# A change to a kernel

A Trainium2 kernel in raw Bass. Each change is traced through the code before it is run; then its result is given, and at the end why.

## The inputs

From the reference program:

~~~python
kernel_name = 'mk_prb_d1_jaxref_r8_7be27f'
_drawn_inputs = setup_inputs
def setup_inputs(seed: int=0):
    np.random.seed(seed)
    _w = jnp.asarray
    def _L0_attn_setup():
        import jax, jax.numpy as jnp
        import numpy as np
        N, L, D_IN, H, HD, D_OUT = (4, 256, 128, 16, 64, 128)
        DIM = H * HD
        key = jax.random.key(seed)
        ks = jax.random.split(key, 5)
        s_in = 1.0 / np.sqrt(D_IN)
        s_d = 1.0 / np.sqrt(DIM)
        return {'data': jax.random.normal(ks[0], (N, L, D_IN), jnp.float32), 'W_qkv': jax.random.uniform(ks[1], (D_IN, 3 * DIM), jnp.float32, -s_in, s_in), 'b_qkv': jax.random.uniform(ks[2], (3 * DIM,), jnp.float32, -s_in, s_in), 'W_out': jax.random.uniform(ks[3], (DIM, D_OUT), jnp.float32, -s_d, s_d), 'b_out': jax.random.uniform(ks[4], (D_OUT,), jnp.float32, -s_d, s_d)}
    _L0_attn_in = _L0_attn_setup()
    def _L0_ffn_setup():
        import jax, jax.numpy as jnp
        import numpy as np
        from jax import lax
        T, B, I, M, O = (32, 64, 128, 128, 128)
        def _xavier(key, shape):
            fan_out, fan_in = shape
            limit = float(np.sqrt(6.0 / (fan_in + fan_out)))
            return jax.random.uniform(key, shape, jnp.float32, -limit, limit)
        key = jax.random.key(seed)
        ks = jax.random.split(key, 9)
        x = jax.random.normal(ks[0], (T, B, I), jnp.float32)
        return {'x': x, 'wf': _xavier(ks[1], (M, I)), 'uf': _xavier(ks[2], (M, M)), 'bf': jnp.zeros((M,), jnp.float32), 'wi': _xavier(ks[3], (M, I)), 'ui': _xavier(ks[4], (M, M)), 'bi': jnp.zeros((M,), jnp.float32), 'wc': _xavier(ks[5], (M, I)), 'uc': _xavier(ks[6], (M, M)), 'bc': jnp.zeros((M,), jnp.float32), 'wo': _xavier(ks[7], (O, I)), 'uo': _xavier(ks[8], (O, M)), 'bo': jnp.zeros((O,), jnp.float32), 'in_c': jnp.zeros((M,), jnp.float32)}
    _L0_ffn_in = _L0_ffn_setup()
    _d = {'L0_attn_data': _L0_attn_in['data'], 'L0_attn_W_qkv': _L0_attn_in['W_qkv'], 'L0_attn_b_qkv': _L0_attn_in['b_qkv'], 'L0_attn_W_out': _L0_attn_in['W_out'], 'L0_attn_b_out': _L0_attn_in['b_out'], 'L0_ffn_wf': _L0_ffn_in['wf'], 'L0_ffn_uf': _L0_ffn_in['uf'], 'L0_ffn_bf': _L0_ffn_in['bf'], 'L0_ffn_wi': _L0_ffn_in['wi'], 'L0_ffn_ui': _L0_ffn_in['ui'], 'L0_ffn_bi': _L0_ffn_in['bi'], 'L0_ffn_wc': _L0_ffn_in['wc'], 'L0_ffn_uc': _L0_ffn_in['uc'], 'L0_ffn_bc': _L0_ffn_in['bc'], 'L0_ffn_wo': _L0_ffn_in['wo'], 'L0_ffn_uo': _L0_ffn_in['uo'], 'L0_ffn_bo': _L0_ffn_in['bo'], 'L0_ffn_in_c': _L0_ffn_in['in_c']}
    _x0 = _d['L0_attn_data']
    _d['L0_attn_data'] = jax.random.normal(jax.random.fold_in(jax.random.key(seed), 1), (8, 512, 128), dtype=_x0.dtype)
    del _x0
    return _d
def setup_inputs(seed=0):
    import zlib
    import numpy as np
    out = dict(_drawn_inputs(seed))
    spreads = {'L0_ffn_bf': (0.0, 0.736),
     'L0_ffn_bi': (0.0, 0.698),
     'L0_ffn_bc': (0.0, 0.1),
     'L0_ffn_bo': (0.0, 0.1),
     'L0_ffn_in_c': (0.0, 0.8)}
    factors = {'L0_attn_W_qkv': 3.775, 'L0_attn_b_out': 3.666}
    for name, (base, spread) in spreads.items():
        noise = np.random.default_rng([zlib.crc32(name.encode()), seed]).standard_normal(out[name].shape)
        drawn = base * np.exp(spread * noise) if base else spread * noise
        out[name] = jnp.asarray(drawn.astype(out[name].dtype))
    for name, factor in factors.items():
        out[name] = (out[name] * factor).astype(out[name].dtype)
    return out
~~~

## The kernel

This version passes the check below. Parts that the changes do not touch are left out, as marked.

~~~python
import concourse.bass as bass
from concourse import mybir
from contextlib import ExitStack
def build_block(nc, data, W_qkv, b_qkv, W_out, b_out, wf, uf, bf, wi, ui, bi, wc, uc, bc, wo, uo, bo, in_c, out):
    f32 = mybir.dt.float32
    f32r = mybir.dt.float32r
    ALU = mybir.AluOpType
    ACT = mybir.ActivationFunctionType
    AX = mybir.AxisListType
    P = 128
    N, L, D = data.shape
    DIM = W_qkv.shape[1] // 3
    PAIRS = DIM // P
    HD = P // 2
    TB = L // P
# ... lines 16 to 18 left out
    STRETCHES = PAIRS // 2
    BIASES = 3 * PAIRS + 6
    B_V, B_OUT, B_F, B_I, B_C, B_O, IN_C = 2 * PAIRS, 3 * PAIRS, 25, 26, 27, 28, 29
# ... lines 22 to 27 left out
    with ctx:
# ... lines 29 to 34 left out
        bcol = sb("bcol", [P, 32])
        bhalf = sb("bhalf", [P, 2])
        bfin = sb("bfin", [P, 1])
        probs = sb("probs", [P, 2, 2, TB, L])
        XH = sb("XH", [P, N, L], f32r)
        XL = sb("XL", [P, N, L], f32r)
        WH = sb("WH", [P, 3 * DIM], f32r)
        WL = sb("WL", [P, 3 * DIM], f32r)
        WO = sb("WO", [P, PAIRS, D])
        VALL = sb("VALL", [P, TB, DIM])
        XSH = sb("XSH", [P, L], f32r)
        XSL = sb("XSL", [P, L], f32r)
# ... lines 47 to 59 left out
        AT = sb("AT", [P, PAIRS, L])
        OT = sb("OT", [P, L])
        TG = sb("TG", [P, L])
        RES = sb("RES", [P, TB, D])
# ... lines 64 to 68 left out
        TM = sb("TM", [4 * TB, P])
        epst = sb("epst", [P, 1])
        spare = sb("spare", [P, 2])
        stats = sb("stats", [P, N, TB, 6])
        std = sb("std", [P, N, TB])
        mv = sb("mv", [P, N, TB, 2])
        rstd = sb("rstd", [P, N, TB])
        x_all = AT[:, :, :].rearrange("p n (b d) -> p n b d", d=D)
        W_raw = probs[:, 0, :, :, :].rearrange("p a b l -> p (a b l)")[:, 0:3 * DIM]
        w_raw = probs[:, 1, 0, 0:2, :].rearrange("p b (w i) -> p (b w) i", w=4)
        brow = probs[0:32, 1, 0, 2, 0:P]
        gw_half = [probs[:, 1, 1, k, :].rearrange("p (w m) -> p w m", m=P) for k in range(2)]
        state, tf, tg = OT[:, :], RES[:, :, :].rearrange("p b d -> p (b d)"), TG[:, :]
        st = ctx.enter_context(nc.psum_tensor("st", [P, 2, 2, L], f32))
# ... lines 83 to 89 stand in the diff
        value_banks = [pv[:, :], misc[:, :]]
        GATES = (0, 2, 1)
        gate_banks = [pv[:, :], mx[:, 1, :], misc[:, :]]
        x_bank = mx[:, 0, :]
        w_banks = [pv[:, :], misc[:, :]]
        passed_sp = sem("passed_sp")
        ld_x0 = sem("ld_x0")
        ld_b, ld_w, ld_wo = sem("ld_b"), sem("ld_w"), sem("ld_wo")
        ld_x = [sem("ld_x12"), sem("ld_x34"), sem("ld_x57")]
        ld_W = [sem("ld_Wq"), sem("ld_Wk"), sem("ld_Wv")]
        id0, id1, ones_set, pads_set, pads_nm, eps_set = sem("id0"), sem("id1"), sem("ones_set"), sem("pads_set"), sem("pads_nm"), sem("eps_set")
        bias_tr, bias_col, bias_half, bias_fold, bias_fin = (sem("bias_tr"), sem("bias_col"), sem("bias_half"),
                                                             sem("bias_fold"), sem("bias_fin"))
        gw_tr, gw_raw, gw_hi, gw_lo = sem("gw_tr"), sem("gw_raw"), sem("gw_hi"), sem("gw_lo")
# ... lines 104 to 107 left out
        wh_done, wl_done = sem("wh_done"), [sem("wl_q"), sem("wl_k"), sem("wl_v")]
# ... lines 109 to 112 left out
        q_done, k_done, v_done, den_done, o_done, tr_done = (
            sem("q_done"), sem("k_done"), sem("v_done"), sem("den_done"), sem("o_done"), sem("tr_done"))
        st_done, mx_done, pv_done = sem("st_done"), sem("mx_done"), sem("pv_done")
        v_evac, q_hi, k_hi, exp_done, pv_evac, o_evac = (
            sem("v_evac"), sem("q_hi"), sem("k_hi"), sem("exp_done"),
# ... lines 118 to 130 left out
        def unnormalised(first, s):
            return AT[:, s % PAIRS, :] if first or s % PAIRS >= 2 else PV2[:, s % PAIRS, :]
# ... lines 133 to 141 left out
        def _(sp):
# ... lines 143 to 149 left out
            sp.dma_start(WO[:, :, :], Wo_v).then_inc(ld_wo, 16)
            sp.dma_start(x_all[:, 3:5, :, :], data_t[:, 3:5, :, :]).then_inc(ld_x[1], 16)
            sp.dma_start(x_all[:, 5:N, :, :], data_t[:, 5:N, :, :]).then_inc(ld_x[2], 16)
            def stage_x(n):
                sp.wait_ge(xl_done, n + 1 if isinstance(n, int) else N)
                sp.dma_start(XSH[:, :].bitcast(f32), XH[:, n, :].bitcast(f32)).then_inc(d_xs, 16)
                sp.dma_start(XSL[:, :].bitcast(f32), XL[:, n, :].bitcast(f32)).then_inc(d_xs, 16)
# ... lines 157 to 163 left out
            def place_max(n, j):
                sp.wait_ge(tm_done, STRETCHES * n + j + 1)
                sp.sem_inc(passed_sp, 1)
                for h in range(2):
                    sp.dma_start(MROW[AUX[h], :, :].bitcast(f32).rearrange("p a (b j) -> p (a b) j", j=P),
                                 TM[2 * TB * h:2 * TB * h + 2 * TB, :]).then_inc(d_m, 16)
            def place_first(a, copied, landed):
                sp.wait_ge(copied, 1)
                for h in range(2):
                    sp.dma_start(MROW[AUX[h], a, :].bitcast(f32).rearrange("p (b j) -> p b j", j=P),
                                 TM[2 * TB * h + TB * a:2 * TB * h + TB * (a + 1), :]).then_inc(landed, 16)
# ... lines 175 to 178 left out
            def step(n, first, last):
                for j in range(STRETCHES):
# ... lines 181 to 185 left out
                    if j == 1 and not last:
                        sp.wait_ge(v_done, 8 * n + 8)
                        sp.wait_ge(q_done, 8 * n + 8)
# ... lines 189 to 206 left out
        def _(pool):
# ... lines 208 to 220 left out
            def lo_weights(i):
                pool.wait_ge(wh_done, i + 1)
                nc.gpsimd.tensor_tensor(WL[:, i * DIM:(i + 1) * DIM], W_raw[:, i * DIM:(i + 1) * DIM],
                                        WH[:, i * DIM:(i + 1) * DIM], ALU.subtract).then_inc(wl_done[i], 1)
            def standardise(n):
                pool.wait_ge(rstd_done, 2 if n < 3 else 3)
                for b in range(TB):
                    nc.gpsimd.tensor_scalar(x_all[:, n, b, :], x_all[:, n, b, :], mv[:, n, b, 0:1], rstd[:, n, b:b + 1],
                                            ALU.subtract, ALU.mult).then_inc(xn_done, 1)
            def lo_gates(k):
                pool.wait_ge(gw_raw, k + 1)
                pool.wait_ge(gw_hi, k + 1)
                nc.gpsimd.tensor_tensor(gwL[:, 4 * k:4 * k + 4, :], gw_half[k], gwH[:, 4 * k:4 * k + 4, :],
# ... lines 234 to 242 stand in the diff
                if not first and s % PAIRS == 0:
                    pool.wait_ge(o_done, n)
                nc.gpsimd.tensor_tensor(AT[:, s % PAIRS, :], unnormalised(first, s), RD[:, s % 2, :],
                                        ALU.mult).then_inc(norm_done, 1)
            def first_sum(n, j, t, s, first):
                pool.wait_ge(exp_done, 4 * t + 2)
                if first:
                    wait(pool, den_done, t - 1)
                else:
                    pool.wait_ge(four_done, fours(n, j) - 1)
                e = probs[:, s % 2, :, :, :]
                nc.gpsimd.tensor_tensor(PSUMK[:, s % 2, :, :], e[:, :, 0, :], e[:, :, 1, :], ALU.add).then_inc(sum_part, 1)
            def second_sum(t, s):
                pool.wait_ge(exp_done, 4 * t + 3)
                pool.wait_ge(sum_part, 2 * t + 1)
                nc.gpsimd.tensor_tensor(PSUMK[:, s % 2, :, :], PSUMK[:, s % 2, :, :], probs[:, s % 2, :, 2, :],
                                        ALU.add).then_inc(sum_part, 1)
            def third_sum(t, s):
                pool.wait_ge(exp_done, 4 * t + 4)
                pool.wait_ge(sum_part, 2 * t + 2)
                nc.gpsimd.tensor_tensor(PSUMK[:, s % 2, :, :], PSUMK[:, s % 2, :, :], probs[:, s % 2, :, 3, :],
                                        ALU.add).then_inc(sum_done, 1)
            def step(n, first, last):
                for j in range(STRETCHES):
# ... lines 267 to 269 left out
                    for k in range(2):
# ... lines 271 to 273 left out
                        if first and s + k + 2 < N:
                            standardise(s + k + 2)
# ... lines 276 to 280 left out
                    elif not first:
# ... lines 282 to 285 left out
        def _(act):
            act.dma_start(brow[0:3 * PAIRS, :], b_qkv.rearrange("(c r) -> c r", r=P)).then_inc(ld_b, 16)
            for i, v in enumerate((b_out, bf, bi, bc, bo, in_c)):
                act.dma_start(brow[B_OUT + i:B_OUT + i + 1, :], v.rearrange("(a r) -> a r", a=1)).then_inc(ld_b, 16)
            act.wait_ge(eps_set, 1)
            nc.scalar.activation(spare[:, 0:1], epst[:, :], ACT.Sqrt)
            def deviation(n0, n1):
                act.wait_ge(bn_done, TB * n1)
                nc.scalar.activation(std[:, n0:n1, :], mv[:, n0:n1, :, 1], ACT.Sqrt, bias=epst[:, :]).then_inc(std_done, 1)
            def hi_x(n):
                act.wait_ge(xt_done, n + 1)
                nc.scalar.copy(XH[:, n, :], x_bank).then_inc(xh_done, 1)
            def hi_weights(i):
                act.wait_ge(ld_W[i], 16)
                nc.scalar.copy(WH[:, i * DIM:(i + 1) * DIM], W_raw[:, i * DIM:(i + 1) * DIM]).then_inc(wh_done, 1)
            def tanh_gate(s, k):
                g = GATES[k]
                act.wait_ge(gate_done, 3 * s + k + 1)
                nc.scalar.activation(tg if g == 2 else gate_banks[k], gate_banks[k], ACT.Tanh,
                                     bias=bcol[:, B_C:B_C + 1] if g == 2 else bhalf[:, g:g + 1],
                                     scale=1.0 if g == 2 else 0.5).then_inc(t_done, 1)
            def hi_state(step, source=misc[:, :]):
                act.wait_ge(state_done, step + 1)
                nc.scalar.copy(DH[:, :], source).then_inc(state_hi, 1)
            def keep_state(s):
                act.wait_ge(state_done, s + 2)
                nc.scalar.copy(state, misc[:, :]).then_inc(state_kept, 1)
            def tanh_h(n):
                act.wait_ge(h_done, n + 1)
                nc.scalar.activation(OT[:, :], misc[:, :], ACT.Tanh, bias=bcol[:, B_O:B_O + 1]).then_inc(ht_done, 1)
            def hi_q(t, s, source):
                act.wait_ge(q_done, t + 1)
                wait(act, st_done, 4 * t - 12)
                nc.scalar.activation(QH[:, s % 4, :], source, ACT.Identity,
                                     bias=bcol[:, s % PAIRS:s % PAIRS + 1]).then_inc(q_hi, 1)
            def hi_k(t, s, source):
                act.wait_ge(k_done, t + 1)
                wait(act, st_done, 4 * t - 12)
                nc.scalar.activation(KH[:, s % 4, :], source, ACT.Identity,
                                     bias=bcol[:, PAIRS + s % PAIRS:PAIRS + s % PAIRS + 1]).then_inc(k_hi, 1)
            def evac_v(projected, half, tb, source):
                act.wait_ge(v_done, projected)
                nc.scalar.copy(VALL[:, tb, half * L:(half + 1) * L], source).then_inc(v_evac, 1)
            def evac_pv(n, t, s):
                act.wait_ge(pv_done, t + 1)
                start = isinstance(n, int) and n == 0
                if start:
                    act.wait_ge(xt_done, s % PAIRS + 1)
                elif s in (0, 1):
                    act.wait_ge(norm_done, t - 7)
                elif s == 2:
# ... lines 337 to 341 left out
                    wait(act, pv_done, t - 1)
                    wait(act, sum_done, t - 1)
                nc.scalar.activation(probs[:, s % 2, :, u, :], st[:, u % 2, :, :], ACT.Exp,
                                     scale=SCALE).then_inc(exp_done, 1)
            def hi_gates(k):
                act.wait_ge(gw_tr, k + 1)
                nc.scalar.mul(gw_half[k], w_banks[k].rearrange("p (w m) -> p w m", m=P),
                              0.5 if k else 1.0).then_inc(gw_raw, 1)
                nc.scalar.mul(gwH[:, 4 * k:4 * k + 4, :], w_banks[k].rearrange("p (w m) -> p w m", m=P),
                              0.5 if k else 1.0).then_inc(gw_hi, 1)
            deviation(0, 1)
            hi_weights(0)
            hi_x(0)
# ... lines 355 to 371 stand in the diff
            def evac_values(t, j):
                for k in range(2):
                    evac_v(6 + t, 1 if j < 2 else 0, 2 * (j % 2) + k, value_banks[k])
            def recur(s):
                tanh_gate(s, 0)
                if s + 1 < N:
                    hi_x(s + 1)
                tanh_gate(s, 1)
                tanh_gate(s, 2)
            def step(n, first, last):
                for j in range(STRETCHES):
                    s, t = 2 * j, 8 * n + 2 * j
                    ahead = not (last and j >= 2)
                    if not (first and j == 0):
                        evac_pv(n, t - 1, s - 1)
                    exps(t, s, 0)
                    exps(t, s, 1)
                    if first and j == 0:
                        hi_q(2, 2, first_q[2])
                        hi_k(2, 2, first_k[2])
                    exps(t, s, 2)
                    if first and j > 0:
                        evac_values(t, j)
                    exps(t, s, 3)
# ... lines 396 to 403 stand in the diff
                        recur(s)
                    for u in range(TB):
                        exps(t + 1, s + 1, u)
                    if first:
                        keep_state(s)
                        hi_state(s + 1)
                    if ahead:
                        if not first:
                            evac_values(t, j)
                        for k in range(2):
                            hi_q(t + 4 + k, s + 4 + k, q_banks[k])
                            hi_k(t + 4 + k, s + 4 + k, k_banks[k])
                    if first:
# ... lines 417 to 425 left out
                    if first and j == 0:
                        deviation(3, N)
            batches(act, step)
        @block.vector
        def _(dve):
            nc.vector.memset(epst[:, :], EPS).then_inc(eps_set, 1)
            def spread(n, blocks=range(TB)):
# ... lines 433 to 435 left out
            def aggregate(n):
                for b in range(TB):
                    dve.wait_ge(bn_part, TB * n + b + 1)
# ... lines 439 to 442 left out
            def invert(k, n0, n1):
                dve.wait_ge(std_done, k + 1)
                nc.vector.reciprocal(rstd[:, n0:n1, :], std[:, n0:n1, :]).then_inc(rstd_done, 1)
            def standardise(n):
                dve.wait_ge(rstd_done, 1)
                for b in range(TB):
                    nc.vector.tensor_scalar(x_all[:, n, b, :], x_all[:, n, b, :], mv[:, n, b, 0:1], rstd[:, n, b:b + 1],
                                            ALU.subtract, ALU.mult).then_inc(xn_done, 1)
            def lo_weights(i):
                dve.wait_ge(wh_done, i + 1)
                nc.vector.tensor_tensor(WL[:, i * DIM:(i + 1) * DIM], W_raw[:, i * DIM:(i + 1) * DIM],
                                        WH[:, i * DIM:(i + 1) * DIM], ALU.subtract).then_inc(wl_done[i], 1)
            def lo_x(n):
                dve.wait_ge(xh_done, n + 1)
                nc.vector.tensor_tensor(XL[:, n, :], x_bank, XH[:, n, :], ALU.subtract).then_inc(xl_done, 1)
            def lo_state(step, source=misc[:, :]):
                dve.wait_ge(state_hi, step + 1)
                nc.vector.tensor_tensor(DL[:, :], source, DH[:, :], ALU.subtract).then_inc(state_lo, 1)
            def forget(s):
                dve.wait_ge(t_done, 3 * s + 1)
                wait(dve, state_kept, s)
                nc.vector.scalar_tensor_tensor(tf, gate_banks[0], 1.0, state, ALU.add, ALU.mult).then_inc(ab_done, 1)
            def admit(s):
                dve.wait_ge(t_done, 3 * s + 3)
                nc.vector.scalar_tensor_tensor(misc[:, :], misc[:, :], 1.0, tg, ALU.add, ALU.mult).then_inc(ab_done, 1)
            def update(s):
                dve.wait_ge(ab_done, 2 * s + 2)
                nc.vector.scalar_tensor_tensor(misc[:, :], tf, 0.5, misc[:, :], ALU.mult, ALU.add).then_inc(state_done, 1)
            def lo_k(t, s, source):
                dve.wait_ge(k_hi, t + 1)
                nc.vector.scalar_tensor_tensor(KL[:, s % 4, :], source,
                                               bcol[:, PAIRS + s % PAIRS:PAIRS + s % PAIRS + 1],
                                               KH[:, s % 4, :], ALU.add, ALU.subtract).then_inc(k_lo, 1)
            def lo_q(t, s, source):
                dve.wait_ge(q_hi, t + 1)
                nc.vector.scalar_tensor_tensor(QL[:, s % 4, :], source, bcol[:, s % PAIRS:s % PAIRS + 1],
                                               QH[:, s % 4, :], ALU.add, ALU.subtract).then_inc(q_lo, 1)
            def maxima(t, s, b, turned=0):
                wait(dve, max_turned, turned)
                dve.wait_ge(mx_done, 4 * t + b + 1)
                nc.vector.tensor_reduce(NM[:, 0:4 * TB].rearrange("p (h a b) -> p h a b", h=2, a=2)[:, :, s % 2, b],
                                        mx[:, :, :], AX.X, ALU.max, negate=True).then_inc(red_done, 1)
            def take_max(count):
                dve.wait_ge(max_turned, count + 1)
                wait(dve, d_m, 32 * count)
                nc.vector.tensor_copy(TM[:, :], mx[0:4 * TB, 0, 0:P]).then_inc(tm_done, 1)
# ... lines 489 to 508 left out
            def join(n, last=False):
                dve.wait_ge(o_done, n + 1)
                dve.wait_ge(ht_done, n + 1)
                nc.vector.scalar_tensor_tensor(OT[:, :], (mx[:, 0, :] if last else mx[:, 1, :]), bfin[:, :], OT[:, :], ALU.add,
                                               ALU.add).then_inc(o_evac, 1)
            def finish(n):
                dve.wait_ge(tr_done, n + 1)
                dve.wait_ge(d_res, 16 * n + 16)
                nc.vector.tensor_tensor(RES[:, :, :], misc[:, :].rearrange("p (b d) -> p b d", d=D), RES[:, :, :],
                                        ALU.add).then_inc(out_done, 1)
            moments(0)
            invert(0, 0, 1)
            standardise(0)
            lo_x(0)
            lo_weights(1)
            dve.wait_ge(bias_col, 1)
            nc.vector.tensor_scalar(bhalf[:, :], bcol[:, B_F:B_F + 2], 0.5, None, ALU.mult).then_inc(bias_half, 1)
            nc.vector.tensor_scalar(state, bcol[:, IN_C:IN_C + 1].to_broadcast([P, L]), 2.0, None,
                                    ALU.mult).then_inc(state_done, 1)
            moments(1)
            moments(2)
            maxima(0, 0, 0)
            lo_q(0, 0, first_q[0])
# ... lines 532 to 548 stand in the diff
            maxima(1, 1, 3)
            lo_k(2, 2, first_k[2])
            dve.wait_ge(d_first, 32)
            take_max(0)
            spread(3, (2, 3))
            aggregate(3)
            def step(n, first, last):
                for j in range(STRETCHES):
                    s, t = 2 * j, 8 * n + 2 * j
                    ahead = not (last and j >= 2)
                    coming = not (last and j == 3)
                    if first and j == 0:
                        maxima(2, 2, 0, 1)
                        lo_q(3, 3, first_q[3])
                        maxima(2, 2, 1)
                        lo_k(3, 3, first_k[3])
                    elif coming:
                        maxima(t + 2, s + 2, 0, STRETCHES * n + j + 1)
                        for b in range(1, TB):
# ... lines 568 to 570 left out
                        lo_x(s + 1)
                        if j == 0:
                            moments(4)
                        admit(s)
                        update(s)
                    if first and j == 0:
                        maxima(2, 2, 2)
                        spread(5, (0, 1))
                        maxima(2, 2, 3)
                        spread(5, (2, 3))
                        maxima(3, 3, 0)
                        aggregate(5)
                        maxima(3, 3, 1)
                        spread(6, (0, 1))
# ... lines 585 to 590 stand in the diff
                    if coming:
                        maxima(t + 3, s + 3, 3)
                    if ahead:
                        for k in range(2):
                            lo_q(t + 4 + k, s + 4 + k, q_banks[k])
                            lo_k(t + 4 + k, s + 4 + k, k_banks[k])
                            if j == 2 and not first and k == 0:
                                finish(n - 1)
                    if first:
                        forget(s + 1)
                        if s + 2 < N:
                            lo_x(s + 2)
                        admit(s + 1)
                    if not first and j != 1 and coming:
                        take_max(STRETCHES * n + j + 1)
                    if not first:
                        for a in range(2):
# ... lines 608 to 615 stand in the diff
                        update(s + 1)
                        if j == 0:
                            spread(6, (2, 3))
                            aggregate(6)
                        lo_state(s + 2)
                    if first and j < 3:
                        divisors(t, s, mx[:, 1, :], t + 1)
                        if j == 0:
                            moments(7)
                        divisors(t + 1, s + 1, mx[:, 0, :], t + 2)
                    elif last and j == 3:
                        divisors(t, s, mx[:, 1, :], PAIRS - 1)
                        divisors(t + 1, s + 1, st[:, 0, 0, :], PAIRS)
                    else:
                        invert_four(n, j)
                    if first and j == 0:
                        invert(2, 3, N)
# ... lines 633 to 635 left out
            nc.vector.tensor_tensor(AT[:, PAIRS - 1, :], misc[:, :], RD[:, 1, :], ALU.mult).then_inc(last_norm, 1)
            join(N - 1, True)
            finish(N - 1)
        @block.tensor
        def _(pe):
# ... lines 641 to 645 left out
            def turn_x(n):
                pe.wait_ge(xn_done, TB * n + TB)
                for b in range(TB):
                    last = nc.tensor.transpose(x_bank[:, b * P:(b + 1) * P], x_all[:, n, b, :], ident[:, :])
                last.then_inc(xt_done, 1)
            def recurrence(g, n, done, at, dst=misc):
                for i, (stationary, moving) in enumerate([(gwH[:, g, :], XH[:, n, :]), (gwL[:, g, :], XH[:, n, :]),
                                                          (gwH[:, g, :], XL[:, n, :]), (gwH[:, 4 + g, :], DH[:, :]),
# ... lines 654 to 659 left out
            def project(n, s, column, done, dst):
                nn = n + s // PAIRS
                c = slice(column + (s % PAIRS) * P, column + (s % PAIRS) * P + P)
                product(dst[:, :], [(WH[:, c], XH[:, nn, :]), (WL[:, c], XH[:, nn, :]),
                                     (WH[:, c], XL[:, nn, :])]).then_inc(done, 1)
# ... lines 665 to 676 left out
            def project_pair(s, k, t, slots):
                groups = []
                for column, dst in ((0, q_banks[k]), (DIM, k_banks[k])):
                    c = slice(column + (s % PAIRS) * P, column + (s % PAIRS) * P + P)
# ... lines 681 to 685 left out
                pair_of_halves(groups, slots, p_half, (q_done, k_done))
            def project_values(t, j, slots, staged):
                half, tb = 1 if j < 2 else 0, 2 * (j % 2)
                c = slice(2 * DIM + half * L, 2 * DIM + (half + 1) * L)
                groups = []
                for k in range(2):
                    b = slice((tb + k) * P, (tb + k + 1) * P)
                    groups.append((value_banks[k], [(XSH[:, b], WH[:, c]), (XSL[:, b], WH[:, c]), (XSH[:, b], WL[:, c])]))
                if 0 in slots:
                    wait(pe, pv_evac, t)
                    if j == 2:
                        pe.wait_ge(d_xs, staged)
                if 3 in slots:
                    pe.wait_ge(v_half, t + 2)
                pair_of_halves(groups, slots, v_half, (v_done, v_done))
            def project_v(half, tb, hi=XSH, lo=XSL, dst=misc):
                c = slice(2 * DIM + half * L, 2 * DIM + (half + 1) * L)
                b = slice(tb * P, (tb + 1) * P)
                product(dst[:, :], [(hi[:, b], WH[:, c]), (lo[:, b], WH[:, c]),
                                    (hi[:, b], WL[:, c])]).then_inc(v_done, 1)
            def score_maxima(t, s, b):
                if b == 0:
                    pe.wait_ge(q_hi, t + 1)
                    pe.wait_ge(k_hi, t + 1)
                wait(pe, red_done, 4 * t + b)
                for h in range(2):
                    last = nc.tensor.matmul(mx[:, h, :], QH[OWN[h], s % 4, b * P:(b + 1) * P], KH[OWN[h], s % 4, :],
                                            start=True, stop=True)
                last.then_inc(mx_done, 1)
            def turn_max(t):
                pe.wait_ge(red_done, 4 * t + 8)
                nc.tensor.matmul(mx[0:HD, 0, 0:P], NM[:, :], ident[:, :], start=True, stop=True).then_inc(max_turned, 1)
            def scores(n, t, s, u, parts=range(4)):
# ... lines 719 to 722 left out
                for i in parts:
# ... lines 724 to 728 left out
                    else:
                        if u == 0 and isinstance(n, int) and n == 0 and s < 2:
                            pe.wait_ge(d_m if s else d_first, 32)
                        elif u == 0 and s % 2 == 0:
# ... lines 733 to 737 left out
            def values(n, t, s, blocks=range(TB)):
                for kb in blocks:
                    for h in range(2):
                        last = nc.tensor.matmul(value_banks[s % 2][OWN[h], :],
                                                VALL[:, kb, s * P + h * HD:s * P + (h + 1) * HD],
                                                probs[:, s % 2, h, kb, :], start=(kb == 0), stop=(kb == TB - 1))
                    if kb == TB - 1:
# ... lines 745 to 758 left out
            def project_out(dst, pairs=range(PAIRS)):
                for c in pairs:
                    last = nc.tensor.matmul(dst, WO[:, c, :], AT[:, c, :], start=(c == 0), stop=(c == PAIRS - 1))
                if c == PAIRS - 1:
                    last.then_inc(o_done, 1)
            def turn_out(n):
                pe.wait_ge(o_evac, n + 1)
                for b in range(TB):
                    last = nc.tensor.transpose(misc[:, b * P:(b + 1) * P], OT[:, b * P:(b + 1) * P], ident[:, :])
# ... lines 768 to 771 left out
                    last = nc.tensor.transpose(w_banks[k][:, i * P:(i + 1) * P], w_raw[:, 4 * k + i, :], ident[:, :])
                last.then_inc(gw_tr, 1)
            def turn_first():
                pe.wait_ge(red_done, 4)
                nc.tensor.matmul(mx[0:HD, 0, 0:P], NM[:, :], ident[:, :], start=True, stop=True).then_inc(first_turned, 1)
            turn_x(0)
            pe.wait_ge(ld_b, 16 * 7)
            nc.tensor.transpose(misc[:, 0:BIASES], brow[0:BIASES, :], ident[0:BIASES, 0:BIASES]).then_inc(bias_tr, 1)
            pe.wait_ge(xl_done, 1)
            pe.wait_ge(wl_done[0], 1)
            project(0, 0, 0, q_done, first_q[0])
            pe.wait_ge(wl_done[1], 1)
            project(0, 0, DIM, k_done, first_k[0])
# ... lines 785 to 811 stand in the diff
            pe.wait_ge(pads_set, 4)
            pe.wait_ge(d_xs, 32)
            def gates(s, evacuated):
                pe.wait_ge(xl_done, s + 1)
                recurrence(0, s, gate_done, s, gate_banks[0])
                pe.wait_ge(red_done, evacuated)
                if s + 1 < N:
                    turn_x(s + 1)
                recurrence(2, s, gate_done, s, gate_banks[1])
                recurrence(1, s, gate_done, s, gate_banks[2])
            def step(n, first, last):
                for j in range(STRETCHES):
                    s, t = 2 * j, 8 * n + 2 * j
                    ahead = not (last and j >= 2)
                    coming = not (last and j == 3)
                    if first and j == 0:
                        pe.wait_ge(first_tm, 1)
                        score_maxima(1, 1, 0)
                        pe.wait_ge(q_lo, 1)
                        pe.wait_ge(k_lo, 1)
                        scores(0, 0, 0, 0, (0, 1, 2))
                        pe.wait_ge(q_lo, 2)
                        pe.wait_ge(k_lo, 2)
# ... lines 835 to 866 stand in the diff
                        pe.wait_ge(q_lo, 4)
                        pe.wait_ge(k_lo, 4)
                        scores(0, 1, 1, 0)
                        pe.wait_ge(t_done, 2)
                        pe.wait_ge(xl_done, 2)
                        score_maxima(2, 2, 2)
                        scores(0, 1, 1, 1)
                        score_maxima(2, 2, 3)
                        scores(0, 1, 1, 2)
                        score_maxima(3, 3, 0)
                        scores(0, 1, 1, 3)
                        score_maxima(3, 3, 1)
                    elif coming:
# ... lines 880 to 882 left out
                        elif j == 2:
                            pe.wait_ge(o_evac, n)
                        score_maxima(t + 2, s + 2, 0)
# ... lines 886 to 891 left out
                    elif first:
                        scores(n, t, s, 1, (0, 1, 2))
                        score_maxima(t + 2, s + 2, 1)
                        scores(n, t, s, 1, (3,))
                        project_values(t, j, (0, 1, 2), 64)
                        scores(n, t, s, 2, (0, 1))
                        score_maxima(t + 2, s + 2, 2)
                        scores(n, t, s, 2, (2, 3))
                        project_values(t, j, (3, 4, 5), 0)
                        scores(n, t, s, 3, (0, 1))
                        score_maxima(t + 2, s + 2, 3)
                        scores(n, t, s, 3, (2, 3))
                        pe.wait_ge(v_evac, 6 + t)
# ... lines 905 to 908 left out
                        score_maxima(t + 3, s + 3, 0)
# ... lines 910 to 912 left out
                        score_maxima(t + 3, s + 3, 1)
                        scores(n, t + 1, s + 1, 3, (2, 3))
                    else:
# ... lines 916 to 918 left out
                        if coming:
                            score_maxima(t + 2, s + 2, 1)
                        if ahead:
                            project_values(t, j, (0,), staged)
                        scores(n, t, s, 2)
                        scores(n, t, s, 3, (0, 1))
                        if coming:
                            score_maxima(t + 2, s + 2, 2)
                        if ahead:
                            project_values(t, j, (1,), staged)
                        scores(n, t, s, 3, (2, 3))
                        scores(n, t + 1, s + 1, 0)
                        if coming:
                            score_maxima(t + 2, s + 2, 3)
                        if ahead:
                            project_values(t, j, (2,), staged)
                        scores(n, t + 1, s + 1, 1)
                        scores(n, t + 1, s + 1, 2, (0, 1))
                        if coming:
                            score_maxima(t + 3, s + 3, 0)
                        scores(n, t + 1, s + 1, 2, (2, 3))
                        if ahead:
                            project_values(t, j, (3,), staged)
                        scores(n, t + 1, s + 1, 3)
                        if coming:
                            score_maxima(t + 3, s + 3, 1)
                    if ahead:
                        project_pair(s + 4, 0, t, (0, 1, 2))
# ... lines 947 to 959 stand in the diff
                        pe.wait_ge(state_kept, s + 1)
                        gates(s + 1, 4 * (t + 4))
                    if j == 1 and not first:
                        pe.wait_ge(v_evac, 6 + t)
                        recurrence(3, n - 1, h_done, N)
                        pe.wait_ge(red_done, 4 * (t + 4))
                        pe.wait_ge(norm_done, 8 * n)
                        project_out(mx[:, 1, :])
                    if j == 2 and not first:
                        pe.wait_ge(v_evac, 6 + t) if ahead else pe.wait_ge(pv_evac, t)
                        turn_out(n - 1)
                    if last and j == 3:
                        pe.wait_ge(pv_evac, t)
                        recurrence(3, N - 1, h_done, N)
                        pe.wait_ge(norm_done, 8 * N - 4)
                        project_out(mx[:, 0, :], range(PAIRS - 4))
                        pe.wait_ge(norm_done, 8 * N - 2)
                        project_out(mx[:, 0, :], range(PAIRS - 4, PAIRS - 2))
                    if first:
                        pe.wait_ge(ab_done, 2 * s + 3)
                    elif ahead:
                        pe.wait_ge(v_evac, 6 + t)
                    else:
                        pe.wait_ge(pv_evac, t)
# ... lines 984 to 994 stand in the diff
                            pe.wait_ge(t_done, 3 * s + 5)
                        if coming:
                            pe.wait_ge(red_done, 4 * (t + 4))
                        sums(t, s, mx[:, 1, :])
                    if first:
                        pe.wait_ge(state_lo, s + 3)
                        pe.wait_ge(state_kept, s + 2)
                    elif j == 1:
                        pe.wait_ge(ht_done, n)
                    elif j == 2:
                        pe.wait_ge(out_done, n)
                    elif last and j == 3:
                        pe.wait_ge(ht_done, N)
                    pe.wait_ge(exp_done, 4 * t + 8)
                    if merged:
# ... lines 1010 to 1015 stand in the diff
                        values(n, t + 1, s + 1, (0, 1))
                        pe.wait_ge(tm_done, STRETCHES * n + j + 2)
                        sums(t + 1, s + 1, mx[:, 0, :])
                        values(n, t + 1, s + 1, (2, 3))
                    else:
                        sums(t + 1, s + 1, st[:, 0, 0, :])
                        values(n, t + 1, s + 1)
            batches(pe, step)
            pe.wait_ge(norm_done, 8 * N - 1)
            project_out(mx[:, 0, :], (PAIRS - 2,))
            pe.wait_ge(last_norm, 1)
            project_out(mx[:, 0, :], (PAIRS - 1,))
            turn_out(N - 1)
# ... lines 1029 to 1047 left out
~~~

## The check

Each version is built for the chip and then run in the instruction-level simulator with its race detector on. The run must end, and the outputs must be finite and agree with the reference within bounds. A version can fail by a data race, a semaphore race, a deadlock, NaN or inf, wrong values, a read of memory that it has not written, or a refusal by the build. The simulator fills memory that was never written with NaN and refuses most reads of bytes that still belong to an earlier tile.

## Change 1, to the kernel above

~~~diff
--- before.py
+++ after.py
@@ -83,7 +83,7 @@
         mx = ctx.enter_context(nc.psum_tensor("mx", [P, 2, L], f32))
         pv = ctx.enter_context(nc.psum_tensor("pv", [P, L], f32))
         misc = ctx.enter_context(nc.psum_tensor("misc", [P, L], f32))
-        first_v = [misc[:, :], pv[:, :], misc[:, :], pv[:, :]]
+        first_v = [pv[:, :], misc[:, :], pv[:, :], misc[:, :]]
         first_q = [st[:, 0, 0, :], st[:, 1, 0, :], pv[:, :], st[:, 0, 0, :]]
         first_k = [st[:, 0, 1, :], st[:, 1, 1, :], misc[:, :], st[:, 0, 1, :]]
         q_banks, k_banks = [st[:, 0, 0, :], st[:, 1, 0, :]], [st[:, 0, 1, :], st[:, 1, 1, :]]
@@ -234,9 +234,9 @@
                                         ALU.subtract).then_inc(gw_lo, 1)
             lo_weights(0)
             lo_weights(2)
+            standardise(1)
             for k in range(2):
                 lo_gates(k)
-            standardise(1)
             def normalise(n, t, s, first=False):
                 pool.wait_ge(rd_done, t + 1)
                 pool.wait_ge(pv_evac, t + 1)
@@ -355,17 +355,17 @@
             act.wait_ge(bias_tr, 1)
             nc.scalar.copy(bcol[:, 0:BIASES], misc[:, 0:BIASES]).then_inc(bias_col, 1)
             hi_weights(1)
+            hi_weights(2)
             hi_state(0, state)
-            hi_q(0, 0, first_q[0])
-            hi_k(0, 0, first_k[0])
-            hi_weights(2)
-            hi_q(1, 1, first_q[1])
-            hi_k(1, 1, first_k[1])
+            for s in range(2):
+                hi_q(s, s, first_q[s])
+                hi_k(s, s, first_k[s])
+            deviation(1, 3)
+            for tb in range(TB):
+                evac_v(tb + 1, 0, tb, first_v[tb])
             for k in range(2):
                 hi_gates(k)
-            deviation(1, 3)
             nc.scalar.activation(spare[:, 1:2], epst[:, :], ACT.Exp)
-            evac_v(1, 0, 0, first_v[0])
             act.wait_ge(bias_half, 1)
             for i in range(3):
                 act.wait_ge(wl_done[i], 1)
@@ -396,8 +396,6 @@
                     if first and j == 0:
                         hi_q(3, 3, first_q[3])
                         hi_k(3, 3, first_k[3])
-                        for tb in range(1, TB):
-                            evac_v(tb + 1, 0, tb, first_v[tb])
                         evac_values(t, j)
                         act.wait_ge(gw_lo, 2)
                     if first:
@@ -532,17 +530,17 @@
             maxima(0, 0, 1)
             lo_k(0, 0, first_k[0])
             maxima(0, 0, 2)
+            invert(1, 1, 3)
             lo_q(1, 1, first_q[1])
             maxima(0, 0, 3)
-            dve.wait_ge(bias_fold, 1)
-            nc.vector.tensor_tensor(bfin[:, :], pv[:, 0:1], bcol[:, B_OUT:B_OUT + 1], ALU.add).then_inc(bias_fin, 1)
             dve.wait_ge(first_turned, 1)
             nc.vector.tensor_copy(TM[:, :], mx[0:4 * TB, 0, 0:P]).then_inc(first_tm, 1)
             lo_k(1, 1, first_k[1])
-            invert(1, 1, 3)
             maxima(1, 1, 0)
             lo_state(0, state)
             maxima(1, 1, 1)
+            dve.wait_ge(bias_fold, 1)
+            nc.vector.tensor_tensor(bfin[:, :], pv[:, 0:1], bcol[:, B_OUT:B_OUT + 1], ALU.add).then_inc(bias_fin, 1)
             spread(3, (0, 1))
             maxima(1, 1, 2)
             lo_q(2, 2, first_q[2])
@@ -585,6 +583,8 @@
                         maxima(3, 3, 2)
                     elif coming:
                         for b in range(TB - 1):
+                            if b == 2 and not ahead:
+                                finish(n - 1)
                             maxima(t + 3, s + 3, b)
                     if first:
                         lo_state(s + 1)
@@ -608,8 +608,6 @@
                             fill_divisors(n, j, t, a)
                     if j == 1 and not first:
                         join(n - 1)
-                    if j == 2 and not first and not ahead:
-                        finish(n - 1)
                     if first or j == 1:
                         take_max(STRETCHES * n + j + 1)
                     if first:
@@ -785,27 +783,19 @@
             project(0, 1, 0, q_done, first_q[1])
             score_maxima(0, 0, 0)
             project(0, 1, DIM, k_done, first_k[1])
+            pe.wait_ge(wl_done[2], 1)
+            pe.wait_ge(bias_col, 1)
+            project_v(0, 0, XH[:, 0, :], XL[:, 0, :], first_v[0])
             score_maxima(0, 0, 1)
-            pe.wait_ge(bias_col, 1)
+            project_v(0, 1, XH[:, 0, :], XL[:, 0, :], first_v[1])
+            score_maxima(0, 0, 2)
+            for tb in range(2, TB):
+                pe.wait_ge(v_evac, tb - 1)
+                project_v(0, tb, XH[:, 0, :], XL[:, 0, :], first_v[tb])
+            score_maxima(0, 0, 3)
             for k in range(2):
+                pe.wait_ge(v_evac, 3 + k)
                 turn_gates(k)
-            score_maxima(0, 0, 2)
-            def fold_bias(pairs):
-                for c in pairs:
-                    last = nc.tensor.matmul(pv[:, 0:1], WO[:, c, :], bcol[:, B_V + c:B_V + c + 1],
-                                            start=(c == 0), stop=(c == PAIRS - 1))
-                if c == PAIRS - 1:
-                    last.then_inc(bias_fold, 1)
-            pe.wait_ge(ld_wo, 16)
-            pe.wait_ge(gw_hi, 1)
-            pe.wait_ge(gw_raw, 1)
-            fold_bias(range(4))
-            score_maxima(0, 0, 3)
-            fold_bias(range(4, PAIRS))
-            pe.wait_ge(wl_done[2], 1)
-            pe.wait_ge(gw_hi, 2)
-            pe.wait_ge(gw_raw, 2)
-            project_v(0, 0, XH[:, 0, :], XL[:, 0, :], first_v[0])
             pe.wait_ge(pads_nm, 1)
             turn_first()
             pe.wait_ge(ones_set, 1)
@@ -835,32 +825,35 @@
                         scores(0, 0, 0, 1, (0,))
                         score_maxima(1, 1, 1)
                         scores(0, 0, 0, 1, (1, 2))
-                        pe.wait_ge(bias_fin, 1)
-                        project(0, 2, 0, q_done, first_q[2])
+                        pe.wait_ge(ld_wo, 16)
+                        pe.wait_ge(gw_raw, 1)
+                        pe.wait_ge(gw_hi, 1)
+                        for c in range(PAIRS):
+                            last = nc.tensor.matmul(pv[:, 0:1], WO[:, c, :], bcol[:, B_V + c:B_V + c + 1],
+                                                    start=(c == 0), stop=(c == PAIRS - 1))
+                        last.then_inc(bias_fold, 1)
                         scores(0, 0, 0, 0, (3,))
                         scores(0, 0, 0, 1, (3,))
                         score_maxima(1, 1, 2)
-                        pe.wait_ge(v_evac, 1)
+                        pe.wait_ge(bias_fin, 1)
+                        project(0, 2, 0, q_done, first_q[2])
+                        pe.wait_ge(gw_raw, 2)
+                        pe.wait_ge(gw_hi, 2)
                         project(0, 2, DIM, k_done, first_k[2])
+                        score_maxima(1, 1, 3)
                         scores(0, 0, 0, 2)
-                        score_maxima(1, 1, 3)
                         scores(0, 0, 0, 3)
                         pe.wait_ge(exp_done, 3)
                         project(0, 3, 0, q_done, first_q[3])
                         project(0, 3, DIM, k_done, first_k[3])
                         turn_max(0)
                         pe.wait_ge(q_lo, 3)
-                        project_v(0, 1, XH[:, 0, :], XL[:, 0, :], first_v[1])
                         pe.wait_ge(k_lo, 3)
-                        project_v(0, 2, XH[:, 0, :], XL[:, 0, :], first_v[2])
+                        project_values(0, 0, (0, 1, 2), 64)
                         pe.wait_ge(tm_done, 1)
                         score_maxima(2, 2, 0)
-                        pe.wait_ge(v_evac, 2)
-                        project_v(0, 3, XH[:, 0, :], XL[:, 0, :], first_v[3])
-                        pe.wait_ge(v_evac, 4)
-                        project_values(0, 0, (0, 1, 2), 64)
+                        project_values(0, 0, (3, 4, 5), 0)
                         score_maxima(2, 2, 1)
-                        project_values(0, 0, (3, 4, 5), 0)
                         pe.wait_ge(v_evac, 6)
                         pe.wait_ge(gw_lo, 2)
                         gates(0, 10)
@@ -947,13 +940,13 @@
                         if not first:
                             project_values(t, j, (4, 5), 0)
                         project_pair(s + 5, 1, t, (0, 1))
-                    if coming:
+                    if coming and ahead:
                         score_maxima(t + 3, s + 3, 2)
                     if ahead:
                         project_pair(s + 5, 1, t, (2,))
                         project_pair(s + 4, 0, t, (3, 4, 5))
                         project_pair(s + 5, 1, t, (3, 4, 5))
-                    if coming:
+                    if coming and ahead:
                         score_maxima(t + 3, s + 3, 3)
                     if first:
                         pe.wait_ge(ab_done, 2 * s + 2)
@@ -984,11 +977,15 @@
                     pe.wait_ge(exp_done, 4 * t + 4)
                     pe.wait_ge(v_evac, 8 * n + (4 if j < 2 else 8))
                     values(n, t, s, (0, 1))
-                    if coming:
+                    if coming and not ahead:
+                        score_maxima(t + 3, s + 3, 2)
+                    elif coming:
                         if first:
                             pe.wait_ge(xl_done, min(s + 3, N))
                         turn_max(t + 2)
                     values(n, t, s, (2, 3))
+                    if coming and not ahead:
+                        score_maxima(t + 3, s + 3, 3)
                     merged = not (first and j < 3) and not (last and j == 3)
                     if not merged:
                         if first:
@@ -1010,6 +1007,8 @@
                         values(n, t + 1, s + 1, (0, 1))
                         if ahead:
                             pe.wait_ge(k_lo, t + 6)
+                        else:
+                            turn_max(t + 2)
                         four_sums(t)
                         values(n, t + 1, s + 1, (2, 3))
                     elif coming:
~~~

### Trace

1. Hunks in order.
   - `first_v` swaps order: pv, misc, pv, misc.
   - Pool: `standardise(1)` (reads `mv`, `rstd`, writes `x_all[:,1]`) moves ahead of both `lo_gates`.
   - ACT prologue: `hi_weights(2)` is earlier; q/k 0 and 1, then `deviation(1,3)`, four `evac_v`, then `hi_gates`.
   - ACT step: three `evac_v` are removed.
   - DVE prologue: `invert(1,1,3)` is earlier; the `bfin` read of `pv[:,0:1]` is later, after `maxima(1,1,1)`.
   - DVE step: `finish(n-1)` of the last batch, j=2, moves before `maxima(t+3,.,2)`.
   - PE prologue: four `project_v` stand among the first maxima, `turn_gates` follows, and the bias fold leaves.
   - PE first stretch: the fold enters before `project(0,2,0)`; three `project_v` leave.
   - PE last batch, j=2: `score_maxima(t+3)` blocks 2 and 3 and `turn_max(t+2)` move later.

2. pv and misc in the prologue, PE order. misc first holds the bias transpose, which ACT copies to `bcol`; `pe.wait_ge(bias_col, 1)` stands before any `project_v`. Block 0 goes to pv and block 1 to misc. Block 2 to pv waits `v_evac` 1 and block 3 to misc waits `v_evac` 2. `turn_gates(0)` to pv waits 3, which is block 2 evacuated, and `turn_gates(1)` to misc waits 4, block 3. ACT evacuates tb 0..3 with `v_done` 1..4, all incremented by PE alone. Each wait matches the last reader of its bank, so the two-bank rotation is sound.

3. Operands of those projections. They read `WH`/`WL` columns 2048..3071 and `XH[:,0]`, `XL[:,0]`. `wl_done[2]` is waited by PE and is raised by Pool after `wh_done` 3. `xl_done` 1 was waited before project(0,0). The VALL writes of half 0 have no earlier user. All operands are written before their first read.

4. Does the prologue cycle?
   - ACT `hi_weights(2)` needs only `ld_W[2]`. `hi_state(0)` needs `state_done` 1, raised on DVE after `lo_weights(1)` (`wh_done` 2) and `bias_col`, both earlier on ACT.
   - `hi_k(1)` needs `k_done` 2, which PE issues after `score_maxima(0,0,0)`; that needs `q_hi` 1 and `k_hi` 1, earlier on ACT.
   - `deviation(1,3)` needs `bn_done` 12, from `moments(1)` and `moments(2)`, before DVE's first maxima.
   - PE before `score_maxima(0,0,3)` needs `v_evac` 2, after that deviation on ACT.
   - DVE `invert(1,1,3)` needs `std_done` 2, whose ACT instruction needs no later DVE work.
   - Pool `standardise(1)` needs `rstd_done` 2, after `maxima(0,0,2)`. PE reaches that block once `wl_done[2]` is up, and Pool raises it before `standardise(1)`.
   
   Every edge points backwards, so no cycle is found here.

5. Does the earlier `standardise(1)` meet other bytes? It touches AT row 1 and `rstd[:,1]`, `mv[:,1]`. `rstd_done` 2 covers `invert(1,1,3)`. The gate halves sit in `probs[:,1,1,k]`. `turn_x(1)` still waits `xn_done` 8. No overlap exists.

6. Gates to fold, bank pv. `hi_gates(0)` reads w_banks[0]=pv in two instructions, raising `gw_raw` and `gw_hi`. PE waits both to 1 before the fold writes `pv[:,0:1]`, and `ld_wo` 16; `bcol` is covered by `bias_col`. The fold starts with c=0 and stops with c=7, so the bits of the bank are cleared first. DVE waits `bias_fold`, reads pv and raises `bias_fin`; PE waits it before `project(0,2,0)` into pv. For misc, `gw_raw` 2 and `gw_hi` 2 precede `project(0,2,DIM)`. Both banks are handed over correctly.

7. DVE's later wait: can `bias_fold` block something PE needs first? PE before the fold has issued `score_maxima(1,1,1)` (`red_done` 5, from `maxima(1,1,0)`) and the score parts, which need `q_lo` and `k_lo` 2. `lo_k(1)` stands ahead of `maxima(1,1,0)`. Between fold and `bias_fin`, PE waits `d_first` and `red_done` 6; `maxima(1,1,1)` precedes the bias wait, and `d_first` follows `first_tm`, also earlier on DVE. `lo_state(0)` needs the early `hi_state`. No loop.

8. Next part of the stretch. `score_maxima(1,1,3)` needs `red_done` 7 from `maxima(1,1,2)`, before `lo_q(2)`. `lo_q(2)` needs `hi_q(2)`, after ACT `exps(0,0,1)`, whose scores part 3 is already issued. `project(0,3,..)` into `st[:,0]` keeps `exp_done` 3. `turn_max(0)` needs `red_done` 8 and precedes PE's `q_lo` 3 and `k_lo` 3, so DVE reaches `lo_k(2)`.

9. Removed `v_evac` waits: is pv or misc free for `project_values(0,0,(0,1,2),64)`? Their last contents are q2 and k2, read by ACT `hi_q/hi_k(2)` and DVE `lo_q/lo_k(2)`. `q_lo` 3 and `k_lo` 3 follow both readers. XSH is covered by `d_xs` 32. Counts: `v_done` is 4 plus 2, and ACT `evac_v(6,...)` waits 6; `v_evac` becomes 6, which PE waits before `gates(0,10)` writes pv. At j=1 the total is 8, as `v_evac, 6 + t` with t=2 demands. Nothing is left uncovered.

10. ACT writes to probs. `exps(0,..)` overwrite W_raw in slot 0 after the `wl_done` waits; slot 1 (gate halves) is overwritten by `exps(1,..)` after `gw_lo` 2, which is kept. Pool's `lo_gates` follow `hi_gates`, which depend on no exps. Closed.

11. Last batch, j=2 (N=8, n=7, t=60). PE issues `score_maxima(63,7,0)` and `(63,7,1)`, then `turn_out(6)` into misc after `pv_evac` 60, then `values(60)` blocks 0,1 into pv, then `score_maxima(63,7,2)` needing `red_done` 254. DVE gives that at `maxima(63,7,1)`, then `finish(6)` waits `tr_done` 7, already issued, and `d_res` 112. The printed lines leave out the RES load; in middle batches `finish` also comes ahead of `take_max(4n+3)`. Then `maxima(63,7,2)` proceeds. PE's waits before that block include `exp_done` 244 and `v_evac` 64, both ACT work with no need of later DVE instructions visible.

12. `turn_max(62)` waits `red_done` 256, given by `maxima(63,7,3)`, whose scores are issued after values blocks 2,3. Before it PE waits `out_done` 7 (`finish`, earlier on DVE) and `exp_done` 248. `take_max(31)` follows on DVE, before `fill_divisors` and `invert_four`; `four_sums` follows on PE. The `k_lo, t + 6` wait of the other branch points to `four_sums` writing st, whose body is left out. With `not ahead` nothing new is in st, and `exp_done` 248 ends the reads.

13. Is mx bank 0 overwritten before `take_max(31)` has read it? At j=3 no score_maxima runs; `project_out(mx[:,0,:],...)` comes after the j=3 scores, whose part at u=0 with even s has a wait that is left out but is the one for its MROW copy, fed by `place_max` from `tm_done`. That ordering did not change, and `max_turned` still counts one per stretch.

14. Weighing. No fault appears in the printed lines. The riskiest new access is the reuse of pv through block 2, gate transposes, fold and q2, closed by `pe.wait_ge(v_evac, 3 + k)`, the `gw_raw`/`gw_hi` waits and `pe.wait_ge(bias_fin, 1)`. The residue is a hang through left-out SP or `four_sums` lines in the last batch. The forecast is a pass.

Verdict before the run: it passes the check (chance of passing: 86 in 100).

### Result

The version deadlocked.

~~~text
DeadlockException: Deadlock detected!
simulate(): machine quiescent with 18 timeline(s) still parked — deadlock:
  Core 0: PE waits for DVE, DVE waits for PE.
  The program has branches, so an instruction said to be still to come may never run.
  Core 0: PE is stuck at I-3158 (Matmul
~~~

## Why change 1 failed

Another version passed the same check. Against the failing version:

~~~diff
--- before.py
+++ after.py
@@ -829,9 +829,9 @@
                         pe.wait_ge(gw_raw, 1)
                         pe.wait_ge(gw_hi, 1)
                         for c in range(PAIRS):
-                            last = nc.tensor.matmul(pv[:, 0:1], WO[:, c, :], bcol[:, B_V + c:B_V + c + 1],
+                            folded = nc.tensor.matmul(pv[:, 0:1], WO[:, c, :], bcol[:, B_V + c:B_V + c + 1],
                                                     start=(c == 0), stop=(c == PAIRS - 1))
-                        last.then_inc(bias_fold, 1)
+                        folded.then_inc(bias_fold, 1)
                         scores(0, 0, 0, 0, (3,))
                         scores(0, 0, 0, 1, (3,))
                         score_maxima(1, 1, 2)
~~~

In the changed PE `step(n, first, last)`, the inlined fold runs `last = nc.tensor.matmul(pv[:, 0:1], ...)`. That rebinds the parameter `last`, which is false in the first batch, to an instruction object. An ordinary object counts as true, which fits the result.

At j=0 `ahead` and `coming` are already computed, and at j=1 `last and j >= 2` is still false. At n=0, j=2 (s=t=4), PE gets `ahead` false. DVE and ACT have their own `last`, still false. PE skips `project_pair` and, by `if coming and ahead:`, does not issue `score_maxima(7,7,2)` there. It goes on to `gates(5, 32)`, which holds `pe.wait_ge(red_done, 32)`.

Increment 32 comes from `maxima(7,7,3)`. DVE stops earlier, at `maxima(7,7,2)`, waiting for `mx_done` 31, which PE would raise only after `gates` and `values`. Each waits for the other. The message names PE and DVE; that I-3158 lies in `gates(5, 32)` is likely. It may stand at a wait for `state_lo` in the left-out lines of `recurrence`, since DVE's `lo_state(5)` also comes after `maxima(7,7,2)`. Later, `q_done` and `k_done` would fall short too.

The new name `folded` leaves `last` alone in both lines: a cure. The rule is Python scoping, from the code. A chip would hang as well: the Trainium skill's page on debugging hangs lists unsatisfiable semaphore waits as a cause. Not run. In the passing kernel the assignment was local to `fold_bias`.

The trace in hindsight. Step 6 missed the fault, though what it says of the banks holds. It checked the fold's bank, flags and semaphores, but not the name in `last = nc.tensor.matmul(...)`, which the same function takes as a parameter. `ahead = not (last and j >= 2)` and `coming = not (last and j == 3)` are recomputed every trip, and the removed `def fold_bias(pairs):` had given the name its own scope.

Steps 1, 11 and 12 then took the `not ahead` branches as belonging to the last batch alone. Running n=0, j=2 after the fold would have shown PE holding back `score_maxima(7,7,2)` while `gates(s + 1, 4 * (t + 4))` waits for 32. Step 9 stopped at j=1. Step 14's "No fault appears in the printed lines" is false, since the rebinding and the lines that read `last` are printed; its residual suspicion lay in the last batch, not the first.

Step 3 has a false number: `project_v(0, ...)` with DIM 1024 and L 512 reads columns 2048 to 2559, not to 3071. The order checks of steps 2, 4, 7 and 8 agree with the printed lines.

To carry over. When a change inlines a helper's body into a function, compare every name it assigns with that function's parameters, and rerun the later loop trips that read those names.
